# A change to a kernel

A Trainium2 kernel in raw Bass. Each change is traced through the code before it is run; then its result is given, and at the end why.

## The inputs

From the reference program:

~~~python
kernel_name = 'mk_adaln_d1_jaxref_r4_93bb07'
~~~

The reference program's inputs, by name, type and shape:

~~~text
L0_attn_x: float32 [4, 1024, 256]
L0_attn_Wq: float32 [256, 256]
L0_attn_Wk: float32 [256, 256]
L0_attn_Wv: float32 [256, 256]
L0_attn_Wo: float32 [256, 256]
L0_ffn_gate_w: float32 [16, 256]
L0_ffn_w_gate: float32 [16, 256, 128]
L0_ffn_w_up: float32 [16, 256, 128]
L0_ffn_w_down: float32 [16, 128, 256]
L0_ffn_ws_gate: float32 [256, 128]
L0_ffn_ws_up: float32 [256, 128]
L0_ffn_ws_down: float32 [128, 256]
L0_c: float32 [4, 256]
L0_wmod: float32 [256, 1536]
~~~

## The kernel

This version passes the check below. Parts that the changes do not touch are left out, as marked.

~~~python
from contextlib import ExitStack
import concourse.bass as bass
from concourse import mybir
ALU = mybir.AluOpType
ACT = mybir.ActivationFunctionType
AX = mybir.AxisListType
F32 = mybir.dt.float32
BF16 = mybir.dt.bfloat16
I32 = mybir.dt.int32
U32 = mybir.dt.uint32
ds = bass.ds
SP, PE = mybir.EngineType.SP, mybir.EngineType.PE
P = 128
# ... lines 14 to 16 left out
UNROLL = 4
def bass_adaln_attention_moe(nc, x, wq, wk, wv, wo, gate_w, w_gate, w_up, w_down, ws_gate, ws_up,
                             ws_down, cond, w_mod, out):
    B, T, D = x.shape
# ... lines 21 to 24 left out
    TOPK, ROUTE_SCALE = 2, 2.5
# ... lines 26 to 28 left out
    TPB = T // P
    TILES = B * TPB
# ... lines 31 to 33 left out
    MAX_TILES = (B * T * TOPK - NE) // P + NE
    MAX_TILES += -MAX_TILES % UNROLL
    MIN_TILES = B * T * TOPK // P
    SURE = MIN_TILES + UNROLL
    SPARE = SURE + 2 * UNROLL - MIN_TILES
# ... lines 39 to 46 left out
    PER_HALF = GROUP * P * TOPK // P
    PART = GROUP // 2
    PARTS = HALVES + 1
    EARLY = 3 * UNROLL
# ... lines 51 to 53 left out
    assert ((FULL_BY + 1) * GROUP * P * TOPK - NE * (P - 1)) / P > EARLY - 1
# ... lines 55 to 57 left out
    with ExitStack() as ctx:
# ... lines 59 to 63 left out
        ys = nc.dram_tensor("ys", (TOPK * B * T + NPAD * P, D), F32, kind="Internal").ap()
        mod_rows_out = nc.dram_tensor("mod_rows_out", (B, 4 * D), F32, kind="Internal").ap()
        bank = [ctx.enter_context(nc.psum_tensor(f"bank{i}", [P, 512], F32)) for i in range(8)]
        ident = sb("ident", [P, P])
# ... lines 68 to 79 left out
        token2 = sb("token2", [P, TILES])
# ... lines 81 to 105 left out
        GA, SB_, CB, GB = range(4)
# ... lines 107 to 120 left out
        xs = sb("xs", [P, TILES * D])
# ... lines 122 to 134 left out
        sm_ga = sb("sm_ga", [NB, D])
        at_stats = sb("at_stats", [P, 6])
        at_mv = sb("at_mv", [P, 2])
        at_rs = sb("at_rs", [P, 2])
        at_xn_sb = sb("at_xn_sb", [P, D])
        at_ht = sb("at_ht", [P, C, P])
        qt = sb("qt", [P, C, P])
        v_aug = sb("v_aug", [P, H, DA])
        m_sink = sb("m_sink", [P, H])
        m_win = sb("m_win", [P, H])
        less_sink = sb("less_sink", [P, H])
        less_max = sb("less_max", [P, H])
        p_sink = sb("p_sink", [P, H, SINKS])
        p_win = sb("p_win", [P, H, P])
        p_flat = p_win[:].rearrange("p h n -> p (h n)")
        mod = p_flat[0:B, 0:6 * D]
        pt_sink = sb("pt_sink", [H * SINKS, P])
        pt_win = sb("pt_win", [P, H, P])
        rden = sb("rden", [P, H])
        o_n = sb("o_n", [P, H, DH])
        o_t = sb("o_t", [P, C, P])
        o_g = sb("o_g", [P, D])
        sm_q = o_n[:].rearrange("p h s -> p (h s)")[0:NB, :]
        sm_x1 = o_g[0:NB, :]
        st = sb("st", [P, TPB, 6])
        mv = sb("mv", [P, TPB, 2])
        veps = sb("veps", [P, TPB])
        rstd = sb("rstd", [P, TPB])
        less_mean = sb("less_mean", [P, TPB])
# ... lines 164 to 169 stand in the diff
        logit = sb("logit", [P, TPB, NE])
        top_v = sb("top_v", [P, TPB, 8])
        top_i = sb("top_i", [P, TPB, 8], U32)
        top_if = sb("top_if", [P, GROUP, TOPK])
        hot = sb("hot", [P, TOPK, GROUP, NE])
        mask_b = sb("mask_b", [P, GROUP, NE], BF16)
        mask_sum = sb("mask_sum", [P, NE])
        counted_b = sb("counted_b", [P, HALVES + 1, NE], BF16)
        place = sb("place", [P, GROUP, NE])
        at_place = sb("at_place", [P, TOPK, GROUP, NE])
        slot_f = sb("slot_f", [P, TOPK, GROUP])
        slot_i = sb("slot_i", [P, TOPK, TPB], I32)
        val_all = sb("val_all", [P, TOPK, TILES])
        e_neg = sb("e_neg", [P, TOPK * TILES])
        score = sb("score", [P, TOPK, TILES])
        total = sb("total", [P, TILES])
        w_tok = sb("w_tok", [P, TOPK * TILES])
        tile_no = sb("tile_no", [P, 1])
        ones_row = sb("ones_row", [P, SEG])
        seg_step = sb("seg_step", [P, SEG])
        tile_e = sb("tile_e", [P, TABLE])
        table_mem = [wmod_flat[:, n * 2 * P:n * 2 * P + 2 * P] for n in range(6)]
        seg_c = table_mem[0][:, 0:SEG]
        seg_k = table_mem[1][:, 0:NE + SEG]
        seg_n = table_mem[2][:, 0:SEG]
        seg_end = table_mem[3][:, 0:SEG]
        seg_at = table_mem[4][:, 0:SEG + 1]
        seg_sel = table_mem[5].rearrange("p (n s) -> p n s", n=2)
        seg_jump = table_mem[0][:, SEG:2 * SEG]
        full_c = sb("full_c", [P, NE])[:]
        full_end = table_mem[2][:, 0:NE + 1]
        full_sel = wmod_flat[:, 6 * P:6 * P + 2 * EARLY * NE].rearrange("p (n t e) -> p n t e", n=2, t=EARLY)
        full_sum = table_mem[5][:, 0:2 * EARLY].rearrange("p (n t) -> p n t", n=2)
# ... lines 203 to 208 left out
        misc = sb("misc", [1, NE + 1], I32)
        xt = p_flat[:, 0:UNROLL * DX].rearrange("p (k d) -> p k d", d=DX)
        first_xt = [p_flat[:, n * DX:(n + 1) * DX] for n in range(H * P // DX)]
        first_xt += [wmod_flat[:, 12 * P + n * DX:12 * P + (n + 1) * DX] for n in range(EARLY - len(first_xt))]
        def xt_tile(t):
            return first_xt[t] if t < EARLY else xt[:, t % UNROLL, :]
        def xt_loads(t):
            return max(t // UNROLL + 1, EARLY // UNROLL) * 16
        pt_flat = pt_win[:].rearrange("p h n -> p (h n)")
        y_sb = pt_flat[:, 0:UNROLL * D].rearrange("p (k d) -> p k d", d=D)
        row_i = sb("row_i", [P, SURE + UNROLL], I32)
        PAIR = 2
        PAIRS = TILES // PAIR
        AHEAD = 2 * (HALVES - 2) - 1
        got_mem = [h_flat[:, n * 1024:(n + 1) * 1024] for n in range(2)]
        got_mem += [wmod_flat[:, n * 1024:(n + 1) * 1024] for n in range(3)] + [pt_flat[:, 1024:2048]]
        RING = len(got_mem)
        got_mem = [got_mem[p % RING] for p in range(AHEAD)]
        got_mem += [w_gu[:, n * 1024:(n + 1) * 1024] for n in range(PAIRS - AHEAD)]
        got_pair = [m.rearrange("p (t n d) -> p t n d", t=PAIR, n=TOPK) for m in got_mem]
        LAG = 2 * UNROLL
        def half_loaded(h):
            started = lambda h: (h + 1) * PER_HALF + NE
            return started(h) if h >= FULL_BY else min(started(h) + EARLY, started(FULL_BY))
        def weigh_at(t):
            d, odd = divmod(t - half_loaded(0) - LAG - 2, 2)
            return d if d >= 0 and not odd and d < TILES else None
        KEEP = half_loaded(0) + 2 * LAG + UNROLL
# ... lines 237 to 242 stand in the diff
        col_ready mod_out mod_first mod_in sm_gate_sb
        sm_veps sm_rs sm_xnr sm_chain sm_hr sm_kqr sm_vr sm_ps sm_sub sm_exp sm_ptr
        sm_or sm_otr sm_done
        at_ch at_xn at_xnt at_h at_q at_k at_v at_qs at_ks at_vs at_log at_sub
        at_exp at_pt at_pts at_o at_on at_ot at_ots at_out at_x
        ln_ch ln_veps ln_rstd x_centred x_scaled h_cent h_ready wsd_ready
# ... lines 249 to 254 stand in the diff
        ld_x = [sem(f"ld_x{b}") for b in range(B)]
        (xt_in, ex_tr_ps, ex_ht, ex_gu_ps, ex_silu, ex_act_sb, ex_w, ex_y_ps, ex_y_sb, row_ready,
         y_out) = [
            [sem(f"{n}{k}") for k in range(UNROLL)] for n in """
            xt_in ex_tr_ps ex_ht ex_gu_ps ex_silu ex_act_sb ex_w ex_y_ps ex_y_sb row_ready
            y_out""".split()]
        scattered = [sem(f"scattered{j}") for j in range(0, TPB, 2)]
        got_in = [sem(f"got_in{r}") for r in range(RING)]
        got_late = sem("got_late")
        def got_sem(p):
            if p < AHEAD:
                return got_in[p % RING], 16 * PAIR * (p // RING + 1)
            if p == AHEAD:
                return got_late, 16 * PAIR
            return ld_x[p - AHEAD - 1], 32 + 16 * PAIR
        def got(d, n):
            return got_pair[d // PAIR][:, d % PAIR, n, :]
        def xcols(t):
            return xs[:, ds(t * D, D)]
        def part_no(half, lo=0):
            return half + (half == HALVES - 1 and lo > 0)
        def mbc(b, kind, n=1):
            return mod_bc[:, ds(b * (4 * D) + kind * D, n * D)]
        class Chain:
            def __init__(self, eng, s, i=0, per=0, at=0):
                self.eng, self.s, self.i, self.per, self.n = eng, s, i, per, at
            def done(self, ins, alone=False):
                ins.then_inc(self.s, 1)
# ... lines 283 to 289 left out
        def row_col(t):
            return t if t < SURE else SURE + t % UNROLL
# ... lines 292 to 299 left out
        def tile_count(eng):
            eng.wait_ge(S["tables"], 3)
            last4 = eng.value_load(misc[0:1, NE:NE + 1], min_val=SURE // UNROLL,
                                   max_val=MAX_TILES // UNROLL - 1)
            return last4, eng.snap(last4 + 1)
        def table(engine, first, n, top):
            return nc.values_load_multi_w_load_instructions(
                tab[0:1, ds(first, n)], (engine,), min_val=0, max_val=top,
                skip_runtime_bounds_check_because="the experts' numbers and tiles are clamped where the table is made")[1]
        block = ctx.enter_context(nc.Block())
        @block.sync
        def _(sp):
# ... lines 312 to 315 left out
            sp.dma_start(xcols(TPB - 1), x[0, T - P:T, :]).then_inc(S["ld_last"], 16)
# ... lines 317 to 347 left out
                    sp.wait_ge(S["h_ready"], TPB + 2 + 3 * (n * C + c))
                    sp.dma_start(gu[:, :, c, n * M:(n + 1) * M],
                                 w[:, c * P:(c + 1) * P, :].rearrange("e p m -> p e m")).then_inc(S["ld_exp"], 16)
            sp.wait_ge(S["h_ready"], TPB + 2 + 3 * 2 * C)
            sp.dma_start(w_dn[:].rearrange("p (e n) -> p e n", n=D),
                         w_down.rearrange("e p n -> p e n")).then_inc(S["ld_exp"], 16)
            sp.wait_ge(S["const"], N_CONST)
            for s in range(SPARE):
                r = (NE * CAP + s) * P
                sp.dma_start(slots[r:r + P, :], pad_rows(NE + s)).then_inc(S["pad_dmas"], 16)
            def load(row, k, t=SURE):
                sp.dma_start(xt_tile(t) if t < EARLY else xt[:, k, :], slots[ds(row, P), :]).then_inc(xt_in[k], 16)
            sp.wait_ge(S["early_ready"], 1)
            sp.wait_ge(S["at_pt"], B * (HG + 1))
            for s in scattered:
                sp.wait_ge(s, 2 * 16 * TOPK * (FULL_BY + 1) // GPB)
            for t in range(EARLY):
                if t % UNROLL == 0:
                    rows = table(SP, TABLE + t, UNROLL, ROWS - P)
                load(rows[t % UNROLL], t % UNROLL, t)
            sp.wait_ge(S["tables"], 1)
            pad_experts(sp, SP, 0)
            pad_experts(sp, SP, NE // 2)
            sp.wait_ge(S["tables"], 2)
            def load_rows(d):
                p, i = divmod(d, PAIR)
                if RING <= p < AHEAD:
                    sp.wait_ge(S["out_ready"], (p - RING + 1) * PAIR)
# ... lines 376 to 382 stand in the diff
            def half_done(h):
                for k in range(UNROLL):
                    sp.wait_ge(y_out[k], half_loaded(h) // UNROLL * 16)
            loaded = kept = 0
            for t in range(EARLY, SURE):
                k, n = t % UNROLL, t // UNROLL
                if k == 0:
                    rows = table(SP, TABLE + t, UNROLL, ROWS - P)
                if t == EARLY:
                    sp.wait_ge(S["pad_dmas"], 16 * (SPARE + NE))
                    for s in scattered:
                        sp.wait_ge(s, 2 * 16 * TOPK * B)
                used = n if t >= EARLY + UNROLL else 1
                sp.wait_ge(ex_tr_ps[k], used)
                sp.wait_ge(row_ready[k], used)
                load(rows[k], k)
                if weigh_at(t + 1) is not None:
                    if loaded % GROUP == 0:
                        half_done(loaded // GROUP)
                    load_rows(loaded)
                    loaded += 1
                if t >= KEEP and (t - KEEP) % 2 == 0:
                    save(kept, 1)
                    kept += 1
                if t == SURE - UNROLL:
                    last4, fours = tile_count(sp)
            with sp.Fori(SURE // UNROLL, fours) as u:
                rows = table(SP, u * UNROLL + TABLE, UNROLL, ROWS - P)
# ... lines 411 to 414 left out
            for d in range(loaded, AHEAD * PAIR):
# ... lines 416 to 424 left out
            for d in range(AHEAD * PAIR, TILES):
                load_rows(d)
            for t in range(kept, TILES - GROUP, PAIR):
                save(t, PAIR)
            for t in range(TILES - GROUP, TILES):
                save(t, 1)
            sp.wait_ge(S["saved"], 16 * (kept + (TILES - GROUP - kept) // PAIR + GROUP))
        @block.gpsimd
        def _(pool):
            c = Chain(pool, S["const"])
            c.done(pool.memset(ident[:], 0.0))
            c.done(pool.affine_select(out=ident[:], in_=ident[:], pattern=[[-1, P]], compare_op=ALU.not_equal,
# ... lines 437 to 448 left out
            c.done(pool.tensor_copy(ident_b[:], ident[:]))
# ... lines 450 to 478 left out
            c.done(pool.iota(token2[:], pattern=[[2 * P, TILES]], base=0, channel_multiplier=2,
                             allow_small_or_imprecise_dtypes=True))
            c.done(pool.iota(pads[:, D::2], pattern=[[P, NPAD]], base=TOPK * B * T - 1, channel_multiplier=1,
# ... lines 482 to 496 left out
            def scatter(j):
                for k in range(TOPK):
# ... lines 499 to 501 left out
            def scale(b, j):
                pool.wait_ge(S["x_centred"], scale_no(b, j) + 1)
                pool.tensor_tensor(scaled[:, j, :], scaled[:, j, :], mbc(b, CB), ALU.mult).then_inc(S["x_scaled"], 1)
# ... lines 505 to 507 left out
            scale(0, 0)
            scale(0, 1)
            for b in range(B):
                rsqrt(b, 1)
                scale(b, 2)
                scale(b, 3)
# ... lines 514 to 516 left out
                scale(b, 4)
# ... lines 518 to 520 left out
                pool.tensor_tensor(wsd_gated[:], wsd_sb[:], mbc(b, GB), ALU.mult).then_inc(S["wsd_ready"], 1)
                if b > 0:
                    scatter(GROUP + 2)
                scale(b, 5)
# ... lines 525 to 530 left out
                scale(b, 6)
# ... lines 532 to 537 left out
                if b + 1 < B:
                    if b == 0:
                        pool.wait_ge(S["mod_in"], 16 * (B - 1))
                    scale(b + 1, 0)
                    scale(b + 1, 1)
                scatter(2)
                scatter(3)
            for part in range(HALVES - 1, PARTS):
                pool.wait_ge(S["slots_ready"], part + 1)
                for i in range(PART):
                    scatter(GROUP + (part - HALVES + 1) * PART + i)
            def put(col, k):
                pool.indirect_dma_start(out=ys, out_offset=bass.IndirectOffsetOnAxis(ap=row_i[:, col:col + 1], axis=0),
                                        in_=y_sb[:, k, :], in_offset=None).then_inc(y_out[k], 16)
            def add_out(d):
                pool.wait_ge(S["gated_ready"], d + 1)
                pool.tensor_tensor(xcols(d), xcols(d), got(d, 0), ALU.add).then_inc(S["out_ready"], 1)
            for t in range(SURE):
                pool.wait_ge(row_ready[t % UNROLL], t // UNROLL + 1)
                pool.wait_ge(ex_y_sb[t % UNROLL], t // UNROLL + 1)
                put(row_col(t), t % UNROLL)
                d = weigh_at(t - 2)
                if d is not None:
                    add_out(d)
                if t == SURE - UNROLL:
                    last4, fours = tile_count(pool)
            with pool.Fori(SURE // UNROLL, fours) as u:
                n = pool.snap(u + 1)
                for k in range(UNROLL):
# ... lines 567 to 573 stand in the diff
            copy = lambda o, i: act.activation(o, i, ACT.Copy)
            for cols, s in ((slice(0, 2 * D), "ld_wmod"), (slice(2 * D, 6 * D), "ld_wmod_rows")):
                act.dma_start(wmod_sb[:, :, cols], w_mod[:, cols].rearrange("(c p) n -> p c n", p=P)).then_inc(S[s], 16)
            act.dma_start(sm_q, x[:, T - P - SINKS:T - P, :]).then_inc(S["ld_small"], 16)
            act.wait_ge(S["ld_cond"], 16)
            act.activation(cond_act[:], cond_in[:], ACT.Silu).then_inc(S["cond_ready"], 1)
            act.wait_ge(S["setup_ps"], COND_T)
            copy(cond_t[:].rearrange("p c b -> p (c b)"), bank[0][:, 0:C * B]).then_inc(S["cond_ready"], 1)
            act.wait_ge(S["const"], 3)
            act.activation(silu_first[:], minus_half[0:1, 0:1], ACT.Exp)
            for n, done in ((1, MOD_GA_SB), (2, MOD_CB_GB)):
                act.wait_ge(S["setup_ps"], done)
                copy(mod[:, n * 2 * D:(n + 1) * 2 * D], bank[4 + n][0:B, :]).then_inc(S["mod_rows"], 1)
            def small_probs():
                act.wait_ge(S["sm_ps"], 2)
                copy(sm_pt[:].rearrange("p b n -> p (b n)"), bank[2][0:H * SINKS, 0:B * NB]).then_inc(S["sm_ptr"], 1)
            def small_out_t():
                act.wait_ge(S["sm_ps"], 4)
                copy(sm_ot[:].rearrange("p c n -> p (c n)"), bank[3][:, 0:C * NB]).then_inc(S["sm_otr"], 1)
            def tanh(b, j):
                act.wait_ge(S["gu_ps"], b * TPB + j)
                act.activation(sg[:, (j - 1) % UNROLL, :], bank[1][:, NE:NE + M], ACT.Tanh, scale=0.5)\
                    .then_inc(S["tanh_ready"], 1)
            def act_copy(b, j):
                act.wait_ge(S["aps_ready"], b * TPB + j - 1)
                copy(act_t[:, (j - 2) % UNROLL, :], bank[2][:, 0:P]).then_inc(S["act_t_sb"], 1)
            def h_copy(b, j):
                act.wait_ge(S["tr_ps"], b * TPB + j + 1)
                copy(ht[:, j % UNROLL, :, :].rearrange("p c n -> p (c n)"), bank[0][:, 0:D]).then_inc(S["tr_sb"], 1)
            def at_exp(b, g):
# ... lines 604 to 607 left out
                for i in range(4):
                    h = 4 * g + i
                    last = act.activation(p_win[:, h, :], bank[4 + g % 2][:, i * P:(i + 1) * P], ACT.Exp, scale=SCALE,
# ... lines 611 to 619 left out
            def centre(b, j):
# ... lines 621 to 623 left out
                act.activation(scaled[:, j, :], xcols(b * TPB + j), ACT.Identity, bias=less_mean[:, j:j + 1])\
                    .then_inc(S["x_centred"], 1)
            def second_keys(b, heads):
                for i in heads:
                    last = act.activation(kt_bd[:, 1, i, :], bank[4][:, 2 * P:3 * P], ACT.Copy,
                                          scale=own_rows[:, i:i + 1])
# ... lines 630 to 648 left out
            act.activation(sm_p[:], sm_p[:], ACT.Exp, scale=SCALE).then_inc(S["sm_exp"], 1)
# ... lines 650 to 712 left out
                act.wait_ge(ex_tr_ps[k], n)
                copy(ht[:, k, :, :].rearrange("p c n -> p (c n)"), bank[k % 2][:, 0:D]).then_inc(ex_ht[k], 1)
            def ex_y(k, n, stored):
                act.wait_ge(ex_y_ps[k], n)
                if stored is not None:
                    act.wait_ge(y_out[k], stored * 16)
                copy(y_sb[:, k, :], bank[6 + k % 2][:, 0:D]).then_inc(ex_y_sb[k], 1)
            def ex_s(k, n):
                act.wait_ge(ex_gu_ps[k], n)
                act.activation(sg[:, k, :], bank[2 + k % 2][:, 0:P], ACT.Silu).then_inc(ex_silu[k], 1)
            def weigh(d):
                act.wait_ge(*got_sem(d // PAIR))
                if d > 0:
                    act.wait_ge(S["both_ready"], d if d < HEAD else d - 1)
                act.activation(first_bank(d)[:, 0:D], got(d, 0), ACT.Copy, scale=w_tok[:, d:d + 1])\
                    .then_inc(S["part_ready"], 1)
            ex_h(0, 1)
            act.wait_ge(S["tables"], 1)
            act.activation(e_neg[:], val_all[:].rearrange("p k t -> p (k t)"), ACT.Exp, scale=-1.0)\
                .then_inc(S["e_ready"], 1)
            act.activation(silu_first[:], ones_row[0:1, 0:1], ACT.Silu)
            for t in range(SURE):
                k, n = t % UNROLL, t // UNROLL + 1
                if t < SURE - 1:
                    ex_h((k + 1) % UNROLL, n if k < UNROLL - 1 else n + 1)
                ex_s(k, n)
                if t >= 1:
                    ex_y((t - 1) % UNROLL, (t - 1) // UNROLL + 1, (t - 1) // UNROLL if t > UNROLL else None)
# ... lines 741 to 746 stand in the diff
                n = act.snap(u + 1)
                ex_h(0, n)
                for k in range(UNROLL):
                    if k < UNROLL - 1:
                        ex_h(k + 1, n)
                    ex_s(k, n)
                    ex_y((k - 1) % UNROLL, n if k >= 1 else u, u if k >= 1 else u - 1)
# ... lines 754 to 760 stand in the diff
            mm = nc.tensor.matmul
            def transpose(o, i):
                n = i.shape[0]
                return nc.tensor.transpose(o, i, ident[0:n, 0:n])
            def at_tr(b):
                pe.wait_ge(S["at_xn"], b + 1)
                for k in range(C):
                    last = transpose(bank[7][:, k * P:(k + 1) * P], at_xn_sb[:, k * P:(k + 1) * P])
                last.then_inc(S["at_xnt"], 1)
            def at_qkv(b):
                pe.wait_ge(S["at_h"], b * C + C)
                for w, c, o, s in ((wk_sb, 0, bank[5][:, 0:P], "at_k"), (wq_sb, 0, bank[4][:, 0:P], None),
                                   (wq_sb, 1, bank[4][:, P:2 * P], None), (wk_sb, 1, bank[4][:, 2 * P:3 * P], "at_q")):
                    for k in range(C):
                        last = mm(o, w[:, k, c * P:(c + 1) * P], at_ht[:, k, :], start=(k == 0), stop=(k == C - 1))
                    if s:
                        last.then_inc(S[s], 1)
                for k in range(C):
                    last = mm(bank[6][:, 0:D], at_ht[:, k, :], wv_sb[:, k, :], start=(k == 0), stop=(k == C - 1))
                last.then_inc(S["at_v"], 1)
            pe.wait_ge(S["const"], 2)
            pe.wait_ge(S["cond_ready"], 1)
            for k in range(C):
                last = transpose(bank[0][:, k * B:(k + 1) * B], cond_act[:, k * P:(k + 1) * P])
            last.then_inc(S["setup_ps"], 1)
            pe.wait_ge(S["cond_ready"], 2)
            pe.wait_ge(S["ld_wmod"], 16)
            for s in range(2 * C):
                for k in range(C):
                    last = mm(bank[2][:, s * B:(s + 1) * B], wmod_sb[:, k, s * P:(s + 1) * P], cond_t[:, k, :],
# ... lines 791 to 797 left out
            for n in (1, 2):
                for k in range(C):
                    last = mm(bank[4 + n][0:B, :], cond_t[:, k, :], wmod_sb[:, k, n * 2 * D:(n + 1) * 2 * D],
# ... lines 801 to 808 left out
            for n, w in enumerate((wk_sb, wq_sb)):
                for c in range(C):
                    o = (n * C + c) * NB
                    for k in range(C):
                        last = mm(bank[1][:, o:o + NB], w[:, k, c * P:(c + 1) * P],
# ... lines 814 to 820 left out
            for b in range(B):
                for k in range(C):
                    last = mm(bank[2 + b // 2][0:H * SINKS, (b % 2) * D:(b % 2 + 1) * D],
# ... lines 824 to 829 left out
            mm(bank[1][0:NB, 0:D], pick_rows[:], mod[:, 2 * D:3 * D], start=True, stop=True)\
                .then_inc(S["setup_ps"], 1)
            logits = bank[0][0:NB, 0:B * H * SINKS].rearrange("q (b h k) -> q b h k", b=B, h=H)
            mm(bank[0][0:NB, 0:B * H * SINKS], ident_b[0:NB, 0:NB], small_mask_b[:], start=True, stop=False,
               skip_group_check=True)
            for c in range(C):
                last = mm(logits.rearrange("q b (c i) k -> q c i b k", c=C)[:, c], sm_q_t[:, c, :],
# ... lines 837 to 846 left out
            def small_values():
                pe.wait_ge(S["sm_ptr"], 1)
                pe.wait_ge(S["sm_vr"], B + 1)
                for b in range(B):
                    last = mm(bank[3][0:NB, 0:H * DA], sm_pt[:, b, :], sink_v[:, b * H * DA:(b + 1) * H * DA],
# ... lines 852 to 859 left out
            def small_project():
                pe.wait_ge(S["sm_otr"], 1)
                for k in range(C):
                    last = mm(bank[3][0:NB, 0:D], sm_ot[:, k, :], wo_sb[:, k, :], start=(k == 0), stop=(k == C - 1))
                last.then_inc(S["sm_ps"], 1)
            def at_sinks(b):
                pe.wait_ge(S["at_qs"], b * 2 + 1)
                for c in range(C):
                    last = mm(bank[7][:, c * CH * SINKS:(c + 1) * CH * SINKS], qt[:, c, :],
                              sink_kt[:, c, :, ds(b * SINKS, SINKS)], start=True, stop=True)
                last.then_inc(S["at_log"], 1)
            def at_logits(b, g):
# ... lines 872 to 877 left out
                mm(o, ident_b[:], causal_b[:].unsqueeze(1).to_broadcast([P, 4, P]), start=True, stop=False,
                   skip_group_check=True)
                c, i = divmod(4 * g, CH)
                mm(o, qt[:, c, :], kt_bd[:, c, i:i + 4, :].rearrange("p i n -> p (i n)"), start=False, stop=True,
# ... lines 882 to 893 left out
            def at_values(b, heads):
                if heads[0] == 0:
                    wait_apart(pe, S["at_pts"], b * (HG + 1) + HG + 1)
                    mm(bank[7][:, 0:H * DA], pt_sink[:], sink_v[:, ds(b * (H * DA), H * DA)], start=True, stop=False,
                       skip_group_check=True)
                for h in heads:
                    last = mm(bank[7][:, h * DA:(h + 1) * DA], pt_win[:, h, :], v_aug[:, h, :], start=False,
# ... lines 901 to 909 left out
            def at_project(b):
                pe.wait_ge(S["at_ots"], b + 1)
                for k in range(C):
                    last = mm(bank[5][:, 0:D], o_t[:, k, :], wo_sb[:, k, :], start=(k == 0), stop=(k == C - 1))
# ... lines 914 to 919 left out
            def gate_up(b, j, first=False):
# ... lines 921 to 924 left out
                for k in range(C):
                    last = mm(bank[1][:, 0:NR], ht[:, (j - 1) % UNROLL, k, :], w_route[:, k, :],
# ... lines 927 to 933 left out
            def down(b, j, first=False, part=None):
                pe.wait_ge(S["act_t_sb"], b * TPB + j - 2)
                if part is not None:
# ... lines 937 to 943 left out
                mm(bank[3][:, 0:D], act_t[:, (j - 3) % UNROLL, :], wsd_gated[:], start=True, stop=True)\
                    .then_inc(S["y_ps"], 1)
            def rank(half, lo, hi, added):
# ... lines 947 to 949 left out
                mm(o, ones_b[:], counted_b[:, half, :].unsqueeze(1).to_broadcast([P, hi - lo, NE]), start=True,
                   stop=False, skip_group_check=True)
                mm(o, before_b[:], mask_b[:, lo:hi, :].rearrange("p t e -> p (t e)"), start=False, stop=False,
                   skip_group_check=True)
                for i in range(hi - 1):
                    to = max(i + 1, lo)
                    last = mm(bank[3][:, D + to * NE:D + hi * NE], ones_b[:],
                              mask_b[:, i:i + 1, :].to_broadcast([P, hi - to, NE]), start=False,
                              stop=(i == hi - 2), skip_group_check=True)
                if half == EARLY_AT:
                    last = mm(bank[3][:, D + GROUP * NE:D + (GROUP + 1) * NE], ones_b[:], counted_b[:, FULL_BY + 1, :],
# ... lines 961 to 1031 left out
            def ex_tr(k, n, t=None):
                pe.wait_ge(xt_in[k], n * 16 if t is None else xt_loads(t))
                x = xt[:, k, :] if t is None else xt_tile(t)
# ... lines 1035 to 1038 left out
            rank(HALVES - 1, 0, PART, TILES - 3)
# ... lines 1040 to 1045 left out
            rank(HALVES - 1, PART, GROUP, TILES - 2)
            pe.wait_ge(S["rt_ch"], RT_CH * HALVES + RT_PAIR - AFTER_COUNTED)
            mm(bank[5][:, 0:SEG], ones_b[:], counted_b[:, 1:, :].rearrange("p l e -> p (l e)"), start=True, stop=True)\
                .then_inc(S["cnt_ps"], 1)
            down(B, 1, part=HALVES)
            pe.wait_ge(S["lg_ready"], TILES)
            pe.wait_ge(S["act_t_sb"], TILES)
            pe.wait_ge(S["ld_exp"], 16 * (2 * C + 1))
            def ex_gu(k, n):
                pe.wait_ge(ex_ht[k], n)
                pe.wait_ge(ex_w[k], n)
                for half in range(2):
                    for c in range(C):
                        last = mm(bank[2 + k % 2][:, half * P:(half + 1) * P],
# ... lines 1060 to 1062 left out
            def ex_dn(k, e, n, twice=True):
# ... lines 1064 to 1066 left out
                mm(bank[6 + k % 2][:, 0:D], act_t[:, k, :], w_dn[:, ds(e, D)], start=True, stop=True)\
                    .then_inc(ex_y_ps[k], 1)
            for t in range(SURE):
                k, n = t % UNROLL, t // UNROLL + 1
                if t < SURE - 1:
                    ex_tr((k + 1) % UNROLL, None, t + 1)
                if t == 1:
                    pe.wait_ge(S["y_added"], TILES)
                ex_gu(k, n)
                if t == 0:
                    down(B, 2)
                if t == TABLE_AT:
                    pe.wait_ge(S["seg_ready"], 1)
                    mm(bank[4][:, 0:2 * P], ones_b[:], seg_diag[:].rearrange("p n t -> p (n t)"), start=True, stop=True)\
                        .then_inc(S["seg_ps"], 1)
                if t >= 1:
                    ex_dn((k - 1) % UNROLL, e[(k - 1) % UNROLL], n if k >= 1 else n - 1, t >= 3)
                if t == EARLY:
                    pe.wait_ge(S["tables"], 2)
                if k == 0 and t > 0:
                    e = table(PE, t, UNROLL, (NE - 1) * 2 * M)
                if t == SURE - UNROLL:
                    last4, fours = tile_count(pe)
            with pe.Fori(SURE // UNROLL, fours) as u:
                e = table(PE, u * UNROLL - 1, UNROLL + 1, (NE - 1) * 2 * M)
                n = pe.snap(u + 1)
                ex_tr(0, n)
                ex_dn(UNROLL - 1, e[0], u)
                for k in range(UNROLL):
                    if k < UNROLL - 1:
                        ex_tr(k + 1, n)
                    ex_gu(k, n)
                    if k >= 1:
# ... lines 1100 to 1105 stand in the diff
            ls = bank[7][:, 0:H * SINKS].rearrange("q (h k) -> q h k", h=H)
            lws = [bank[4 + g % 2][:].rearrange("q (h k) -> q h k", h=4) for g in range(HG)]
            def at_norm(b, at):
                at.done(v.bn_stats(at_stats[:], xcols(b * TPB + TPB - 1)), alone=True)
                at.done(v.bn_aggr(at_mv[:], at_stats[:]))
                v.tensor_scalar(at_rs[:, 0:1], at_mv[:, 1:2], EPS, None, ALU.add).then_inc(S["ln_veps"], 1)
            def at_xn(b):
                dve.wait_ge(S["ln_rstd"], norm_no(b, "a"))
                v.tensor_scalar(at_xn_sb[:], xcols(b * TPB + TPB - 1), at_mv[:, 0:1], at_rs[:, 1:2], ALU.subtract,
                                ALU.mult).then_inc(S["at_xn"], 1)
            def at_modulate(b):
                dve.wait_ge(S["at_xnt"], b + 1)
                for k in range(C):
                    v.tensor_scalar(at_ht[:, k, :], bank[7][:, k * P:(k + 1) * P],
                                    mod_col[:, ds(b + (C + k) * B, 1)], mod_col[:, ds(b + k * B, 1)],
                                    ALU.mult, ALU.add).then_inc(S["at_h"], 1)
            def at_keys(b):
                dve.wait_ge(S["at_k"], b + 1)
                v.tensor_tensor(kt_bd[:, 0, :, :], bank[5][:, 0:P].unsqueeze(1).to_broadcast([P, CH, P]),
                                own_rows[:].unsqueeze(2).to_broadcast([P, CH, P]), ALU.mult).then_inc(S["at_ks"], 1)
            def at_sink_max(b, at):
                dve.wait_ge(S["at_log"], b * (HG + 1) + 1)
                at.done(v.tensor_reduce(m_sink[:], ls, AX.X, ALU.max))
                at.done(v.tensor_scalar(less_sink[:], m_sink[:], -SCALE, None, ALU.mult))
            def at_less_max(b, g, at):
                dve.wait_ge(S["at_log"], b * (HG + 1) + g + 2)
                hs = slice(4 * g, 4 * g + 4)
                at.done(v.tensor_reduce(m_win[:, hs], lws[g], AX.X, ALU.max))
# ... lines 1134 to 1146 left out
            def at_add(b, at):
                dve.wait_ge(S["at_out"], b + 1)
                at.done(v.tensor_tensor(o_g[:], bank[5][:, 0:D], mbc(b, GA), ALU.mult))
                tail = xcols(b * TPB + TPB - 1)
                v.tensor_tensor(tail, tail, o_g[:], ALU.add).then_inc(S["at_x"], 1)
            def norm_stats(b, n, ln):
                r = range(TPB)[normed(b, n)]
                for j in r:
                    v.bn_stats(st[:, j, :], xcols(b * TPB + j)).then_inc(S["ln_ch"], 1)
# ... lines 1156 to 1167 left out
            def h_tile(b, j, first):
                dve.wait_ge(S["ln_rstd"], norm_no(b, norm_of(b, j)))
                if j == TPB - 1:
                    v.scalar_tensor_tensor(centred[:, 0, :], xcols(b * TPB + j), mv[:, j, 0:1], mbc(b, CB),
                                           ALU.subtract, ALU.mult).then_inc(S["h_cent"], 1)
                if not first:
                    dve.wait_ge(scattered[j // 2], b * (2 * 16 * TOPK))
# ... lines 1175 to 1178 left out
                v.scalar_tensor_tensor(h_sb[:, j, 0:D], scaled[:, j, :] if j < TPB - 1 else centred[:, 0, :],
                                       rstd[:, j:j + 1], mbc(b, SB_), ALU.mult, ALU.add).then_inc(S["h_ready"], 1)
            def activation(b, j):
                k = (j - 1) % TPB
                dve.wait_ge(S["tanh_ready"], b * TPB + j)
                v.scalar_tensor_tensor(act_sb[:, k % UNROLL, :], sg[:, k % UNROLL, :], 1.0, bank[1][:, NE + M:NR],
                                       ALU.add, ALU.mult).then_inc(S["act_ch"], 1)
                v.tensor_scalar(logit[:, k, :], bank[1][:, 0:NE], SATURATED, None, ALU.min)\
                    .then_inc(S["lg_ready"], 1)
                wait_apart(dve, S["act_ch"], b * TPB + j)
                v.scalar_tensor_tensor(act_sb[:, k % UNROLL, :], bank[1][:, NE:NE + M], 0.5,
                                       act_sb[:, k % UNROLL, :], ALU.mult, ALU.mult).then_inc(S["act_ready"], 1)
                wait_apart(dve, S["lg_ready"], b * TPB + j)
                v.max(top_v[:, k, :], logit[:, k, :]).then_inc(S["top_ch"], 1)
                wait_apart(dve, S["top_ch"], b * (2 * TPB) + 2 * j - 1)
                v.max_index(top_i[:, k, :], top_v[:, k, :], logit[:, k, :]).then_inc(S["top_ch"], 1)
            def add_y(b, j):
                dve.wait_ge(S["y_ps"], b * TPB + j - 2)
                x = xcols(b * TPB + j - 3)
                v.tensor_tensor(x, x, bank[3][:, 0:D], ALU.add).then_inc(S["y_added"], 1)
            rt = Chain(dve, S["rt_ch"])
            def chosen(half, lo=0, hi=GROUP):
                b, g = divmod(half, GPB)
# ... lines 1202 to 1205 left out
                rt.done(v.tensor_copy(top_if[:, lo:hi, :], top_i[:, r, 0:TOPK]))
                rt.done(v.tensor_tensor(hot[:, :, lo:hi, :],
                                        expert_no[:].unsqueeze(1).unsqueeze(1).to_broadcast([P, TOPK, n, NE]),
                                        top_if[:, lo:hi, :].rearrange("p t k -> p k t").unsqueeze(3)
                                        .to_broadcast([P, TOPK, n, NE]), ALU.is_equal))
                v.tensor_tensor(mask_b[:, lo:hi, :], hot[:, 0, lo:hi, :], hot[:, 1, lo:hi, :], ALU.add)\
                    .then_inc(S["masks"], 1)
                for col, src in ((D, token2[:, ds(first, n)]), (D + 1, top_if[:, lo:hi, 0])):
                    v.tensor_copy(h_sb[:, r, col], src).then_inc(S["rt_ch"], 1)
                    rt.n += 1
                v.tensor_copy(val_all[:, :, ds(first, n)], top_v[:, r, 0:TOPK].rearrange("p t k -> p k t"))\
# ... lines 1217 to 1232 left out
            def placed(half, lo=0, hi=GROUP):
                g, n, part = half % GPB, hi - lo, part_no(half, lo)
                dve.wait_ge(S["rank_read"], part + 1)
                rt.done(v.tensor_tensor(at_place[:, :, lo:hi, :],
                                        place[:, lo:hi, :].unsqueeze(1).to_broadcast([P, TOPK, n, NE]),
# ... lines 1238 to 1327 left out
            def early_table(step):
                if step == 0:
# ... lines 1330 to 1336 left out
                    tb.done(v.tensor_scalar(full_end[:, 1:], full_c, float(EARLY), None, ALU.min))
                    tb.done(v.tensor_tensor(seg_k[:, 0:NE], full_end[:, 1:], full_end[:, 0:NE], ALU.subtract))
                else:
                    number = expert_no[:, 0:EARLY]
                    tb.done(v.tensor_tensor(full_sel[:, 0], full_end[:, 1:].unsqueeze(1).to_broadcast([P, EARLY, NE]),
                                            number.unsqueeze(2).to_broadcast([P, EARLY, NE]), ALU.is_le))
                    tb.done(v.tensor_tensor(full_sel[:, 1], full_sel[:, 0],
                                            seg_k[:, 0:NE].unsqueeze(1).to_broadcast([P, EARLY, NE]), ALU.mult))
                    tb.done(v.tensor_reduce(full_sum, full_sel, AX.X, ALU.add))
                    v.tensor_copy(tile_e[:, 0:EARLY], full_sum[:, 0]).then_inc(S["tb"], 1)
                    tb.n += 1
                    v.tensor_scalar(tab[:, 0:EARLY], full_sum[0:1, 0], NE - 1.0, 2.0 * M, ALU.min, ALU.mult)\
# ... lines 1349 to 1353 left out
                    v.tensor_scalar(tab[:, TABLE:TABLE + EARLY], full_sum[0:1, 1], float(P), None, ALU.mult)\
                        .then_inc(S["early_ready"], 1)
            def expert_table(step):
# ... lines 1357 to 1366 left out
                elif step == 1:
                    tb.done(v.tensor_tensor(seg_n, seg_k[:, NE:], seg_k[:, 0:SEG], ALU.subtract))
                    tb.done(v.tensor_tensor_scan(seg_end, ones_row[:], seg_n, float(EARLY), ALU.mult, ALU.add))
# ... lines 1370 to 1379 left out
                elif step == 3:
# ... lines 1381 to 1384 left out
                    v.tensor_tensor(seg_diag[:], ident[:].unsqueeze(1).to_broadcast([P, 2, P]),
                                    seg_val[:].unsqueeze(2).to_broadcast([P, 2, P]), ALU.mult).then_inc(S["seg_ready"], 1)
                elif step == 4:
                    dve.wait_ge(S["seg_ps"], 1)
                    tb.done(v.tensor_copy(tile_e[:, EARLY:], bank[4][:, EARLY:TABLE]))
                    v.tensor_scalar(tab[:, EARLY:TABLE], bank[4][0:1, EARLY:TABLE], NE - 1.0, 2.0 * M, ALU.min, ALU.mult)\
                        .then_inc(S["tb"], 1)
                    tb.n += 1
                    tb.done(v.scalar_tensor_tensor(seg_n[0:1, EARLY:TABLE], tile_e[0:1, EARLY:], float(CAP),
                                                   bank[4][0:1, P + EARLY:P + TABLE], ALU.mult, ALU.add))
                    v.tensor_scalar(tab[:, TABLE + EARLY:2 * TABLE], seg_n[0:1, EARLY:TABLE], float(P), None, ALU.mult)\
                        .then_inc(S["tables"], 1)
                elif step == 5:
# ... lines 1398 to 1400 left out
                    v.tensor_scalar(misc[:, NE:NE + 1], n_fours[:, 1:2], -ROUND, float(SURE // UNROLL), ALU.add, ALU.max)\
                        .then_inc(S["tables"], 1)
            DVEE = mybir.EngineType.DVE
            def ex_weights(k, e, n):
                if n is not None:
# ... lines 1406 to 1501 left out
            def token_weights():
# ... lines 1503 to 1509 left out
                for n in range(TOPK):
                    tb.done(v.scalar_tensor_tensor(w_tok[:, n * TILES:(n + 1) * TILES], score[:, n, :], ROUTE_SCALE,
# ... lines 1512 to 1516 left out
            def rows(t, col, k, n):
                dve.wait_ge(xt_in[k], xt_loads(t) if isinstance(t, int) else n * 16)
                x = xt_tile(t) if isinstance(t, int) else xt[:, k, :]
                v.scalar_tensor_tensor(row_i[:, col:col + 1], x[:, D + 1:DX], tile_e[:, ds(t, 1)], x[:, D:D + 1],
                                       ALU.not_equal, ALU.add).then_inc(row_ready[k], 1)
            def both(d):
                dve.wait_ge(S["part_ready"], d + 1)
                v.scalar_tensor_tensor(bank[5][:, d % 2 * D:(d % 2 + 1) * D], got(d, 1), w_tok[:, d + TILES:d + TILES + 1],
                                       first_bank(d)[:, 0:D], ALU.mult, ALU.add).then_inc(S["both_ready"], 1)
            def gated(d):
                dve.wait_ge(S["both_ready"], d + 1)
                v.tensor_tensor(got(d, 0), bank[5][:, d % 2 * D:(d % 2 + 1) * D], mbc(d // TPB, GB), ALU.mult)\
                    .then_inc(S["gated_ready"], 1)
            def loop_rows(u, k, n):
                wait_apart(dve, y_out[k], u * 16)
                rows(u * UNROLL + k, row_col(SURE + k), k, n)
            expert_table(0)
            add_y(B, 1)
            expert_table(1)
            add_y(B, 2)
            for t in range(SURE):
                k, n = t % UNROLL, t // UNROLL + 1
                rows(t, row_col(t), k, n)
                ex_act(k, n)
                if t == EARLY - 2:
                    dve.wait_ge(S["tables"], 2)
                if k == 2:
                    e = table(DVEE, t + 2, UNROLL, (NE - 1) * 2 * M)
                ex_weights((k + 2) % UNROLL, e[(k + 2) % UNROLL], n)
                if weigh_at(t) is not None:
                    both(weigh_at(t))
                if weigh_at(t - 1) is not None:
                    gated(weigh_at(t - 1))
                if t < 2:
                    expert_table(2 + t)
                if t == TABLE_AT or t == TABLE_AT + 1:
                    expert_table(4 + t - TABLE_AT)
                if t == EARLY + 2:
                    token_weights()
                if t == SURE - UNROLL:
                    last4, fours = tile_count(dve)
            with dve.Fori(SURE // UNROLL, fours) as u:
                e = table(DVEE, u * UNROLL + 2, UNROLL, (NE - 1) * 2 * M)
                n = dve.snap(u + 1)
                for k in range(UNROLL):
                    ex_act(k, n)
                    ex_weights((k + 2) % UNROLL, e[k], n)
# ... lines 1564 to 1572 stand in the diff
AFTER_COUNTED = 2
_INS = ["L0_attn_x", "L0_attn_Wq", "L0_attn_Wk", "L0_attn_Wv", "L0_attn_Wo", "L0_ffn_gate_w", "L0_ffn_w_gate",
        "L0_ffn_w_up", "L0_ffn_w_down", "L0_ffn_ws_gate", "L0_ffn_ws_up", "L0_ffn_ws_down", "L0_c", "L0_wmod"]
_OUTS = [((4, 1024, 256), "float32")]
def kernel(**inputs):
    import numpy as _np
    import concourse.bacc as _bacc
    from concourse import mybir as _mybir
    from concourse.bass_utils import run_bass_kernel_spmd as _run
    nc = _bacc.Bacc("TRN2", target_bir_lowering=False, num_devices=1)
    arrays, args = {}, []
    for name in _INS:
        a = _np.ascontiguousarray(inputs[name])
        arrays[f"in_{name}_dram"] = a
        args.append(nc.dram_tensor(f"in_{name}_dram", a.shape, _mybir.dt.from_np(a.dtype), kind="ExternalInput").ap())
    for i, (shape, dtype) in enumerate(_OUTS):
        dt = _mybir.dt.from_np(_np.dtype(dtype))
        args.append(nc.dram_tensor(f"out_{i}_dram", shape, dt, kind="ExternalOutput").ap())
    bass_adaln_attention_moe(nc, *args)
    r = _run(nc, [arrays], core_ids=[0])
    got = tuple(r.results[0][f"out_{i}_dram"] for i in range(len(_OUTS)))
    return got[0]
~~~

## The check

Each version is built for the chip and then run in the instruction-level simulator with its race detector on. The run must end, and the outputs must be finite and agree with the reference within bounds. A version can fail by a data race, a semaphore race, a deadlock, NaN or inf, wrong values, a read of memory that it has not written, or a refusal by the build. The simulator fills memory that was never written with NaN and refuses most reads of bytes that still belong to an earlier tile.

## Change 1, to the kernel above

~~~diff
--- before.py
+++ after.py
@@ -164,6 +164,7 @@
         scaled = sb("scaled", [P, TPB - 1, D])
         centred = sb("centred", [P, 2, D])
         sm_hrep = centred[:].rearrange("p a d -> p (a d)")
+        diag_mem = scaled[:].rearrange("p j d -> p (j d)")
         sg = sb("sg", [P, UNROLL, M])
         act_sb = sb("act_sb", [P, UNROLL, M])
         act_t = sb("act_t", [P, UNROLL, P])
@@ -237,6 +238,15 @@
         def first_bank(d):
             return bank[4] if d < HEAD else bank[d % 2]
         HEAD = sum(weigh_at(t) is not None for t in range(SURE))
+        LAST = 6
+        LAST_AT = TILES - LAST
+        def diagonal_at(t):
+            i = t - EARLY - 3 * UNROLL
+            return divmod(i, TOPK) if 0 <= i < LAST * TOPK else None
+        def diagonal(i, n):
+            return diag_mem[:, (i * TOPK + n) * P:(i * TOPK + n + 1) * P]
+        def last_bank(i):
+            return bank[2 + i // 2][:, i % 2 * D:(i % 2 + 1) * D]
         names = """
         ld_cond ld_wmod ld_small ld_wqk ld_wv ld_ws ld_exp pad_dmas
         const setup_ps cond_ready mod_rows mod_ready ld_wmod_rows ld_last
@@ -249,6 +259,7 @@
         tr_ps tr_sb gu_ps tanh_ready act_ch act_ready aps_ready act_t_sb y_ps y_added lg_ready top_ch rt_ch masks rank_ps
         rank_read slots_ready
         early_ready cnt_ps seg_ready seg_ps tb tables waited_apart e_ready part_ready both_ready gated_ready out_ready saved
+        diag_ready last_sum last_gated last_out
         """.split()
         S = {n: sem(n) for n in names}
         COND_T, MOD_COLS, SMALL_T, MOD_GA_SB, MOD_CB_GB, SMALL_QK, SMALL_V, SMALL_GATE = range(1, 9)
@@ -376,7 +387,10 @@
                 sp.dma_start(got_pair[p][:, i], ys[d * TOPK * P:(d + 1) * TOPK * P, :]
                              .rearrange("(p n) d -> p n d", n=TOPK)).then_inc(got_sem(p)[0], 16)
             def save(t, n):
-                sp.wait_ge(S["out_ready"], t + n)
+                if t + n > LAST_AT:
+                    sp.wait_ge(S["last_out"], t + n - LAST_AT)
+                else:
+                    sp.wait_ge(S["out_ready"], t + n)
                 b, j = divmod(t, TPB)
                 sp.dma_start(out[b, j * P:(j + n) * P, :].rearrange("(t p) d -> p t d", p=P),
                              xs[:, t * D:(t + n) * D].rearrange("p (t d) -> p t d", d=D)).then_inc(S["saved"], 16)
@@ -567,7 +581,7 @@
                     wait_apart(pool, row_ready[k], n)
                     wait_apart(pool, ex_y_sb[k], n)
                     put(row_col(SURE + k), k)
-            for d in range(sum(weigh_at(t - 2) is not None for t in range(SURE)), TILES):
+            for d in range(sum(weigh_at(t - 2) is not None for t in range(SURE)), LAST_AT):
                 add_out(d)
         @block.scalar
         def _(act):
@@ -741,6 +755,11 @@
                 d = weigh_at(t)
                 if d is not None:
                     weigh(d)
+                if diagonal_at(t) is not None:
+                    i, c = diagonal_at(t)
+                    col = c * TILES + LAST_AT + i
+                    act.activation(diagonal(i, c), ident[:], ACT.Copy, scale=w_tok[:, col:col + 1])\
+                        .then_inc(S["diag_ready"], 1)
                 if t == SURE - UNROLL:
                     last4, fours = tile_count(act)
             with act.Fori(SURE // UNROLL, fours) as u:
@@ -754,7 +773,7 @@
             ex_y(UNROLL - 1, fours, last4)
             for k in (UNROLL - 2, UNROLL - 1):
                 wait_apart(act, ex_ht[k], fours)
-            for d in range(HEAD, TILES):
+            for d in range(HEAD, LAST_AT):
                 weigh(d)
         @block.tensor
         def _(pe):
@@ -1100,6 +1119,13 @@
                         ex_dn(k - 1, e[k], n)
             e = table(PE, last4 * UNROLL + UNROLL - 1, 1, (NE - 1) * 2 * M)
             ex_dn(UNROLL - 1, e[0], fours)
+            pe.wait_ge(S["diag_ready"], LAST * TOPK)
+            pe.wait_ge(S["both_ready"], HEAD)
+            for i in range(LAST):
+                pe.wait_ge(*got_sem((LAST_AT + i) // PAIR))
+                for n in range(TOPK):
+                    last = mm(last_bank(i), diagonal(i, n), got(LAST_AT + i, n), start=(n == 0), stop=(n == TOPK - 1))
+                last.then_inc(S["last_sum"], 1)
         @block.vector
         def _(dve):
             v = nc.vector
@@ -1564,9 +1590,22 @@
                     if k > 0:
                         loop_rows(u, k - 1, n)
                 loop_rows(u, UNROLL - 1, n)
-            for d in range(HEAD, TILES):
+            for d in range(HEAD, LAST_AT):
                 both(d)
                 gated(d)
+            def last_gate(i):
+                d = LAST_AT + i
+                dve.wait_ge(S["last_sum"], i + 1)
+                v.tensor_tensor(got(d, 0), last_bank(i), mbc(d // TPB, GB), ALU.mult).then_inc(S["last_gated"], 1)
+            def last_add(i):
+                d = LAST_AT + i
+                dve.wait_ge(S["last_gated"], i + 1)
+                v.tensor_tensor(xcols(d), xcols(d), got(d, 0), ALU.add).then_inc(S["last_out"], 1)
+            last_gate(0)
+            for i in range(1, LAST):
+                last_gate(i)
+                last_add(i - 1)
+            last_add(LAST - 1)
 N_CONST = 32
 RT_CH = 9
 RT_PAIR = 7
~~~

### Trace

1. The hunks in order.
- `diag_mem`: a flat view of `scaled`, 7*256 = 1792 fp32 columns.
- `LAST = 6`, `LAST_AT = 26`, `diagonal_at`, `diagonal` (128-column slices of `diag_mem`), and `last_bank` (banks 2, 3 and 4 in halves of 256 columns).
- Four semaphores: `diag_ready`, `last_sum`, `last_gated`, `last_out`.
- `save` waits on `last_out` where `t + n > 26`.
- GpSimd's `add_out` tail stops at 26.
- ScalarE writes twelve diagonals from `ident` and `w_tok`.
- ScalarE's `weigh` tail stops at 26.
- TensorE gains twelve matmuls into `last_bank`.
- VectorE's `both`/`gated` tail stops at 26, and `last_gate`/`last_add` follow.

2. Sizes. TILES = 4*8 = 32, MIN_TILES = 64, SURE = 68, EARLY = 12. NE is on a line left out; `expert_no[:, 0:EARLY]` suggests at least 12. The `GROUP` line is also left out, and 4 fits `scatter(GROUP + 2)`. With HALVES = 8, AHEAD = 11. Those values serve for the orders below, and the bank arithmetic of `last_bank` does not depend on them.

3. Diagonals. `diagonal_at(t)` uses t-24. At t = 24 it gives (0,0), at t = 29 (2,1), at t = 35 (5,1). The last slice ends at column 12*128 = 1536, inside 1792. The column of `w_tok` is `c * TILES + 26 + i`: 26 for the first and 32+31 = 63 for the last. `token_weights` writes slices `n * TILES:(n + 1) * TILES`, so layout and bounds agree. `diag_ready` reaches 12, which is `LAST * TOPK`.

4. Is `w_tok` written before ScalarE reads it at t = 24? VectorE runs `token_weights()` at t = 14. ScalarE at t = 24 has already passed `ex_s`, which waits `ex_gu_ps`; TensorE's `ex_gu` waits `ex_w[k]`, which the `ex_weights` calls on VectorE's queue feed for tile 24 at t = 22. VectorE is a strict FIFO, so the writes at t = 14 come earlier. The increment inside `ex_weights` is on a left-out line, but its name and wait count fit. The order holds on what is printed.

5. Is `scaled` dead by then? Its users are ScalarE `centre`, GpSimd `scale` and VectorE `h_tile`, all in the attention and routing phase. The last reader, `h_tile`, precedes the expert loop on VectorE's queue, and step 4's chain carries that to ScalarE. A further alias on left-out lines 203 to 208 cannot be excluded, but no printed line shows one. `ident` is written once by GpSimd under `const`, and ScalarE waited `S["const"], 3` early on. Copy with a [P,1] scale is legal, as `second_keys` has it, and ScalarE's queue only gains small ops.

6. TensorE inputs. Tiles 26 to 31 are pairs 13, 14 and 15. `got_sem(13)` gives `ld_x[1]`, then `ld_x[2]` and `ld_x[3]`, each at 32 + 32 = 64: two x-load increments and two loads of 16. TensorE waits for the full count, so the bytes have landed. lhsT is [128,128], rhs is [128,256] and the output is [128,256], within one bank. The product of a diagonal with `got` scales each partition's row by its weight, so two matmuls give the weighted sum. The values are right.

7. Accumulation bits. For i = 0, `start` at n = 0 clears bank 2's bits and n = 1 adds. For i = 1, `start` clears the whole bank's bits again, but group 0 is already complete and its data stays. The Trainium skill's PSUM page says only the bits are cleared. No partial sum is lost.

8. Earlier owners of banks 2, 3 and 4. Tile k uses bank `2 + k % 2` in `ex_gu`. The final `ex_dn(UNROLL - 1, e[0], fours)` needs the activated result of the last tile, so the reads of banks 2 and 3 by ScalarE and VectorE are behind it; its own wait lines are left out. Bank 4 serves `first_bank(d)` for d < HEAD, and `pe.wait_ge(S["both_ready"], HEAD)` covers its last read. From HEAD on, `weigh` uses banks 0 and 1, and `both` uses bank 5. No overlap there.

9. The new banks against their new reader. TensorE, i = 0: two matmuls into bank 2 columns 0:256, then `last_sum` = 1. Next comes i = 1: its only wait is `got_sem(27 // 2)`, pair 13 at 64, which already passed for i = 0. So TensorE goes straight on to write bank 2 columns 256:512. VectorE's `last_gate(0)` waits `last_sum` >= 1 and reads bank 2 columns 0:256. Does anything order that read with the i = 1 matmuls? `last_sum` >= 2 guards only `last_gate(1)`, and TensorE waits on neither `last_gated` nor `last_out`. Nothing orders them.

10. Does the differing half save it? The skill's PSUM page says that a TensorE write and a VectorE access to one bank in the same 32-partition quadrant collide even at disjoint columns, and that the hardware does not arbitrate. Both accesses here cover all 128 partitions, so all four quadrants meet. The same holds for i = 2 and 3 in bank 3 and for i = 4 and 5 in bank 4. If VectorE is still busy with `both`/`gated` for tiles up to 25, the accesses may miss each other in time, yet no semaphore guarantees it. The older code separates halves by wait: `rank` takes an `added` count for bank 3, which shares with `add_y`.

11. The rest of VectorE. `last_gate` writes `got(d, 0)` after both matmuls of i, because the increment sits on the second and matmuls complete in order. `last_add` waits `last_gated` >= i+1, so its same-engine read is guarded. Trips: gate 0; gate 1, add 0; ...; gate 5, add 4; add 5. `last_out` ends at 6. `mbc(3, GB)` is in range.

12. Saves and waits. With `kept` even, `save(24, 2)` asks `out_ready` >= 26, which GpSimd's adds for d = 0..25 reach. `save(26, 2)` asks `last_out` >= 2, and tiles 28 to 31 ask 3 to 6. All can be met, and each new semaphore has one incrementing engine. TensorE's waits depend on SP loads, ScalarE's diagonals and VectorE's HEAD `both` ops, none of which waits for these matmuls. The wait lines for the late loads (416 to 424) are left out. No cycle appears.

13. Weighing. Values, bounds, initialisation and semaphore counts close. The one fault is step 9: TensorE writes the second half of a bank while VectorE may read the first half, with no order between them, three times over. An unordered bank conflict is the forecast first failure, with a smaller chance that the detector looks only at bytes or at actual overlap and lets it by.

Verdict before the run: it fails with a data race (chance of passing: 21 in 100).

### Result

The version failed with a data race.

~~~text
PsumBankConflict: PSUM bank conflict (core 0): DVE READ(bank2) and the earlier PE WRITE(bank2) both use PSUM bank 2, partitions 0-31, and nothing orders them: the earlier instruction is PE instruction #1036 and engine DVE is only synchronized with PE instructions through #1034.
Prior Instruction I-5254 :  PE Matmult out=[dt.float32@bank2_set+256:[[512, 128], [1, 256]]] in=[dt.float32@w_gu_set+2816:[[8192, 128], [1, 256]], dt.float32@scaled_set+384:[[1792, 128], [1, 128]]] start_tensor_calc=False stop_tensor_calc=True tile_size=(128, 128) tile_position=(0, 0)  update:S[last_sum]++1
Current Instruction I-7442 : DVE TensorTensor wait:S[last_sum]>=1 out=[dt.float32@w_gu_set+2048:[[8192, 128], [1, 256]]] in=[dt.float32@bank2_set:[[512, 128], [1, 256]], dt.float32@mod_bc_set+3840:[[4096, 128], [1, 256]]] op=AluOpType.mult  update:S[last_gated]++1
~~~

## Trying a fix

Step 9 found it: PE #1036 is the closing matmul of i = 1, DVE's I-7442 is `last_gate(0)` in bank 2, synchronized only through #1034. Banks 3 and 4 repeat it. Repair: rotate sums over three banks and wait on `last_gated` before reuse.

~~~diff
--- before.py
+++ after.py
@@ -247,5 +247,5 @@
             return diag_mem[:, (i * TOPK + n) * P:(i * TOPK + n + 1) * P]
         def last_bank(i):
-            return bank[2 + i // 2][:, i % 2 * D:(i % 2 + 1) * D]
+            return bank[2 + i % 3][:, 0:D]
         names = """
         ld_cond ld_wmod ld_small ld_wqk ld_wv ld_ws ld_exp pad_dmas
@@ -1124,4 +1124,6 @@
             for i in range(LAST):
                 pe.wait_ge(*got_sem((LAST_AT + i) // PAIR))
+                if i >= 3:
+                    pe.wait_ge(S["last_gated"], i - 2)
                 for n in range(TOPK):
                     last = mm(last_bank(i), diagonal(i, n), got(LAST_AT + i, n), start=(n == 0), stop=(n == TOPK - 1))
~~~

Sums 0 to 2 get separate banks. Sum i from 3 on waits for `last_gated` >= i - 2, so the gate of sum i - 3 has finished reading that bank. That gate needs only an earlier sum, so no cycle arises. The remaining risk is a hidden fault in the left-out wait lines of the late loads or in an unprinted alias of `scaled`; both look unlikely. Chance of passing: 86 in 100.

The patched version passed the check.

The run confirms, in the simulator only (the patched version was not run on a chip), that rotating over banks 2, 3 and 4 with the `last_gated` wait leaves no reported conflict. The patch cures the fault. It gives up TensorE running more than three sums ahead of VectorE's gates; the twelve matmuls and the diagonals stay. Neither hunk was run alone, and no other printed place calls for mending.

## Why change 1 failed

The Trainium skill's PSUM page gives the deciding rule: a TensorE write and a VectorE read must be ordered per bank and 32-partition quadrant, whatever columns they touch. Before the change no printed TensorE matmul followed the final `ex_dn`, and `part_ready` and `both_ready` ordered the tail's bank use between ScalarE and VectorE. On a chip this could also do harm: the page reports an error status and wrong read data when such accesses overlap in time.

The trace in hindsight. Steps 9 and 10 decided the verdict, and both hold. Step 5's claim that `ident` is written once is not exact: `memset` and `affine_select` both write it, as the first two counts of `const`, and ScalarE's wait for 3 covers both.

Step 2's NE and `GROUP` were inferred, as their lines are left out; the operand offsets `w_gu_set+2048` and `+2816` agree with its AHEAD = 11. Steps 4, 8 and 12 leaned on unprinted lines: the increment in `ex_weights` and the waits in `ex_dn` and the late loads. The patched version keeps those lines, so its pass supports them for the simulator only. Step 13's doubt, that the detector might look only at bytes or at actual overlap, is settled for bytes: it reported disjoint columns of one bank, for want of order.

To carry over. When successive matmul results are packed into halves of one PSUM bank and another engine reads each half as it finishes, check that something orders that read and the next matmul into the bank, in either direction, wherever both touch the same 32-partition quadrant, because disjoint columns do not separate the two engines.
